# First full version of the ViT tower block in raw Bass: shifted-patch token embedding, single-chunk SSD attention, and a routed nine-expert FFN with hand-placed semaphores and PSUM banks

A Trainium2 kernel in raw Bass, reviewed for correctness before it was run.

## The reference

~~~python
import numpy as np
import jax
import jax.numpy as jnp
def _softmax(x, axis=-1):
    return jax.nn.softmax(x, axis=axis)
def _gelu(x):
    return jax.nn.gelu(x, approximate=True)
def _silu(x):
    return jax.nn.silu(x)
def _sigmoid(x):
    return jax.nn.sigmoid(x)
def _layernorm(x, axis=-1, eps=1e-05):
    m = jnp.mean(x, axis=axis, keepdims=True)
    v = jnp.var(x, axis=axis, keepdims=True)
    return (x - m) / jnp.sqrt(v + eps)
def _scatter_add(tgt, idx, src, axis=0):
    return tgt.at[idx].add(src)
def _segment_sum(src, seg, n):
    return jax.ops.segment_sum(src, seg, n)
kernel_name = 'mk_vit_tower_d1_tok_img768_r4_924ded'
def setup_inputs(seed: int=0):
    np.random.seed(seed)
    _w = jnp.asarray
    def _rec_inputs():
        import jax
        import jax.numpy as jnp
        _rk = jax.random.key(seed)
        x = -0.000348323 + 0.999952 * jax.random.normal(jax.random.fold_in(_rk, 1), (8, 3, 128, 128), jnp.float32)
        return x
    x = _rec_inputs()
    def _L0_tok_setup():
        import jax, jax.numpy as jnp
        import numpy as np
        PATCH = 16
        def _shifted_concat(x):
            B, C, H, W = x.shape
            xp = jnp.pad(x, ((0, 0), (0, 0), (1, 1), (1, 1)))
            right = xp[:, :, 1:1 + H, 0:W]
            left = xp[:, :, 1:1 + H, 2:2 + W]
            down = xp[:, :, 0:H, 1:1 + W]
            up = xp[:, :, 2:2 + H, 1:1 + W]
            return jnp.concatenate([x, right, left, down, up], axis=1)
        def _patchify(x, p):
            B, C, H, W = x.shape
            h, w = (H // p, W // p)
            x = x.reshape(B, C, h, p, w, p)
            x = x.transpose(0, 2, 4, 3, 5, 1)
            return x.reshape(B, h * w, p * p * C)
        def _layernorm(x, gamma, beta, eps=1e-05):
            mu = jnp.mean(x, axis=-1, keepdims=True)
            var = jnp.var(x, axis=-1, keepdims=True)
            return (x - mu) * jax.lax.rsqrt(var + eps) * gamma + beta
        key = jax.random.key(seed)
        k1, k2 = jax.random.split(key)
        B, H, W = (32, 96, 96)
        patch_dim = PATCH * PATCH * 15
        d_hidn = 192
        x = jax.random.normal(k1, (B, 3, H, W), dtype=jnp.float32)
        gamma = jnp.ones((patch_dim,), dtype=jnp.float32)
        beta = jnp.zeros((patch_dim,), dtype=jnp.float32)
        W_ = jax.random.normal(k2, (patch_dim, d_hidn), dtype=jnp.float32) * patch_dim ** (-0.5)
        b = jnp.zeros((d_hidn,), dtype=jnp.float32)
        return {'x': x, 'gamma': gamma, 'beta': beta, 'W': W_, 'b': b}
    _L0_tok_all = _L0_tok_setup()
    _L0_tok_in = {k: v for k, v in _L0_tok_all.items() if k in ('gamma', 'beta', 'W', 'b')}
    del _L0_tok_all
    def _L0_attn_setup():
        import jax, jax.numpy as jnp
        import numpy as np
        D_MODEL = 192
        D_STATE = 64
        D_CONV = 4
        EXPAND = 2
        HEADDIM = 64
        CHUNK = 64
        D_INNER = EXPAND * D_MODEL
        NHEADS = D_INNER // HEADDIM
        D_IN_PROJ = 2 * D_INNER + 2 * D_STATE + NHEADS
        CONV_DIM = D_INNER + 2 * D_STATE
        B_SZ = 8
        SEQ = 1024
        def _segsum(x):
            T = x.shape[-1]
            lower_strict = jnp.tril(jnp.ones((T, T), bool), -1)
            xe = jnp.where(lower_strict, x[..., :, None], 0.0)
            s = jnp.cumsum(xe, axis=-2)
            lower = jnp.tril(jnp.ones((T, T), bool), 0)
            return jnp.where(lower, s, -jnp.inf)
        def _ssd(x, A, B, C, chunk):
            b, L, h, p = x.shape
            c = L // chunk
            n = B.shape[-1]
            x = x.reshape(b, c, chunk, h, p)
            A = A.reshape(b, c, chunk, h).transpose(0, 3, 1, 2)
            B = B.reshape(b, c, chunk, 1, n)
            C = C.reshape(b, c, chunk, 1, n)
            A_cs = jnp.cumsum(A, axis=-1)
            Lmat = jnp.exp(_segsum(A))
            Y_diag = jnp.einsum('bclhn,bcshn,bhcls,bcshp->bclhp', C, B, Lmat, x)
            decay_states = jnp.exp(A_cs[..., -1:] - A_cs)
            states = jnp.einsum('bclhn,bhcl,bclhp->bchpn', B, decay_states, x)
            states = jnp.concatenate([jnp.zeros_like(states[:, :1]), states], axis=1)
            A_last = jnp.pad(A_cs[..., -1], ((0, 0), (0, 0), (1, 0)))
            decay_chunk = jnp.exp(_segsum(A_last))
            new_states = jnp.einsum('bhzc,bchpn->bzhpn', decay_chunk, states)
            states = new_states[:, :-1]
            Y_off = jnp.einsum('bclhn,bchpn,bhcl->bclhp', C, states, jnp.exp(A_cs))
            return (Y_diag + Y_off).reshape(b, L, h, p)
        key = jax.random.key(seed)
        ks = jax.random.split(key, 6)
        u = jax.random.normal(ks[0], (B_SZ, SEQ, D_MODEL), jnp.float32)
        W_in = jax.random.normal(ks[1], (D_IN_PROJ, D_MODEL), jnp.float32) / np.sqrt(D_MODEL).astype(np.float32)
        conv_w = jax.random.normal(ks[2], (CONV_DIM, 1, D_CONV), jnp.float32) / np.sqrt(D_CONV).astype(np.float32)
        conv_b = jnp.zeros((CONV_DIM,), jnp.float32)
        dt_bias = jax.random.uniform(ks[3], (NHEADS,), jnp.float32, -4.0, 1.0)
        A_log = jnp.full((NHEADS,), -np.log(2.0), jnp.float32)
        D_param = jnp.ones((NHEADS,), jnp.float32)
        norm_w = jnp.ones((D_INNER,), jnp.float32)
        W_out = jax.random.normal(ks[4], (D_MODEL, D_INNER), jnp.float32) / np.sqrt(D_INNER).astype(np.float32)
        return dict(u=u, W_in=W_in, conv_w=conv_w, conv_b=conv_b, dt_bias=dt_bias, A_log=A_log, D_param=D_param, norm_w=norm_w, W_out=W_out)
    _L0_attn_all = _L0_attn_setup()
    _L0_attn_in = {k: v for k, v in _L0_attn_all.items() if k in ('W_in', 'conv_w', 'conv_b', 'dt_bias', 'A_log', 'D_param', 'norm_w', 'W_out')}
    del _L0_attn_all
    def _L0_ffn_setup():
        import jax, jax.numpy as jnp
        import numpy as np
        D_MODEL = 192
        D_FF = 768
        N_EXPERTS = 9
        key = jax.random.key(seed)
        ks = jax.random.split(key, 7)
        scale = 0.02
        return {'x': jax.random.normal(ks[0], (2, 256, D_MODEL), jnp.float32), 'Ws': jax.random.normal(ks[1], (D_MODEL, N_EXPERTS), jnp.float32) * scale, 'bs': jnp.zeros((N_EXPERTS,), jnp.float32), 'W1': jax.random.normal(ks[2], (N_EXPERTS, D_MODEL, D_FF), jnp.float32) * scale, 'b1': jnp.zeros((N_EXPERTS, D_FF), jnp.float32), 'W2': jax.random.normal(ks[3], (N_EXPERTS, D_FF, D_MODEL), jnp.float32) * scale, 'b2': jnp.zeros((N_EXPERTS, D_MODEL), jnp.float32)}
    _L0_ffn_all = _L0_ffn_setup()
    _L0_ffn_in = {k: v for k, v in _L0_ffn_all.items() if k in ('Ws', 'bs', 'W1', 'b1', 'W2', 'b2')}
    del _L0_ffn_all
    return {'x': x, 'L0_tok_gamma': _L0_tok_in['gamma'], 'L0_tok_beta': _L0_tok_in['beta'], 'L0_tok_W': _L0_tok_in['W'], 'L0_tok_b': _L0_tok_in['b'], 'L0_attn_W_in': _L0_attn_in['W_in'], 'L0_attn_conv_w': _L0_attn_in['conv_w'], 'L0_attn_conv_b': _L0_attn_in['conv_b'], 'L0_attn_dt_bias': _L0_attn_in['dt_bias'], 'L0_attn_A_log': _L0_attn_in['A_log'], 'L0_attn_D_param': _L0_attn_in['D_param'], 'L0_attn_norm_w': _L0_attn_in['norm_w'], 'L0_attn_W_out': _L0_attn_in['W_out'], 'L0_ffn_Ws': _L0_ffn_in['Ws'], 'L0_ffn_bs': _L0_ffn_in['bs'], 'L0_ffn_W1': _L0_ffn_in['W1'], 'L0_ffn_b1': _L0_ffn_in['b1'], 'L0_ffn_W2': _L0_ffn_in['W2'], 'L0_ffn_b2': _L0_ffn_in['b2']}
def reference(x, L0_tok_gamma, L0_tok_beta, L0_tok_W, L0_tok_b, L0_attn_W_in, L0_attn_conv_w, L0_attn_conv_b, L0_attn_dt_bias, L0_attn_A_log, L0_attn_D_param, L0_attn_norm_w, L0_attn_W_out, L0_ffn_Ws, L0_ffn_bs, L0_ffn_W1, L0_ffn_b1, L0_ffn_W2, L0_ffn_b2):
    import jax
    import jax.numpy as jnp
    def _L0_tok_ref(x, gamma, beta, W, b):
        import jax, jax.numpy as jnp
        import numpy as np
        PATCH = 16
        def _shifted_concat(x):
            B, C, H, W = x.shape
            xp = jnp.pad(x, ((0, 0), (0, 0), (1, 1), (1, 1)))
            right = xp[:, :, 1:1 + H, 0:W]
            left = xp[:, :, 1:1 + H, 2:2 + W]
            down = xp[:, :, 0:H, 1:1 + W]
            up = xp[:, :, 2:2 + H, 1:1 + W]
            return jnp.concatenate([x, right, left, down, up], axis=1)
        def _patchify(x, p):
            B, C, H, W = x.shape
            h, w = (H // p, W // p)
            x = x.reshape(B, C, h, p, w, p)
            x = x.transpose(0, 2, 4, 3, 5, 1)
            return x.reshape(B, h * w, p * p * C)
        def _layernorm(x, gamma, beta, eps=1e-05):
            mu = jnp.mean(x, axis=-1, keepdims=True)
            var = jnp.var(x, axis=-1, keepdims=True)
            return (x - mu) * jax.lax.rsqrt(var + eps) * gamma + beta
        xs = _shifted_concat(x)
        tokens = _patchify(xs, PATCH)
        normed = _layernorm(tokens, gamma, beta)
        return jnp.einsum('bnd,de->bne', normed, W) + b
    def _L0_attn_ref(u, W_in, conv_w, conv_b, dt_bias, A_log, D_param, norm_w, W_out):
        import jax, jax.numpy as jnp
        import numpy as np
        D_MODEL = 192
        D_STATE = 64
        D_CONV = 4
        EXPAND = 2
        HEADDIM = 64
        CHUNK = 64
        D_INNER = EXPAND * D_MODEL
        NHEADS = D_INNER // HEADDIM
        D_IN_PROJ = 2 * D_INNER + 2 * D_STATE + NHEADS
        CONV_DIM = D_INNER + 2 * D_STATE
        B_SZ = 8
        SEQ = 1024
        def _segsum(x):
            T = x.shape[-1]
            lower_strict = jnp.tril(jnp.ones((T, T), bool), -1)
            xe = jnp.where(lower_strict, x[..., :, None], 0.0)
            s = jnp.cumsum(xe, axis=-2)
            lower = jnp.tril(jnp.ones((T, T), bool), 0)
            return jnp.where(lower, s, -jnp.inf)
        def _ssd(x, A, B, C, chunk):
            b, L, h, p = x.shape
            c = L // chunk
            n = B.shape[-1]
            x = x.reshape(b, c, chunk, h, p)
            A = A.reshape(b, c, chunk, h).transpose(0, 3, 1, 2)
            B = B.reshape(b, c, chunk, 1, n)
            C = C.reshape(b, c, chunk, 1, n)
            A_cs = jnp.cumsum(A, axis=-1)
            Lmat = jnp.exp(_segsum(A))
            Y_diag = jnp.einsum('bclhn,bcshn,bhcls,bcshp->bclhp', C, B, Lmat, x)
            decay_states = jnp.exp(A_cs[..., -1:] - A_cs)
            states = jnp.einsum('bclhn,bhcl,bclhp->bchpn', B, decay_states, x)
            states = jnp.concatenate([jnp.zeros_like(states[:, :1]), states], axis=1)
            A_last = jnp.pad(A_cs[..., -1], ((0, 0), (0, 0), (1, 0)))
            decay_chunk = jnp.exp(_segsum(A_last))
            new_states = jnp.einsum('bhzc,bchpn->bzhpn', decay_chunk, states)
            states = new_states[:, :-1]
            Y_off = jnp.einsum('bclhn,bchpn,bhcl->bclhp', C, states, jnp.exp(A_cs))
            return (Y_diag + Y_off).reshape(b, L, h, p)
        b, L, _ = u.shape
        zxbcdt = u @ W_in.T
        z = zxbcdt[..., :D_INNER]
        xBC = zxbcdt[..., D_INNER:D_INNER + CONV_DIM]
        dt = jax.nn.softplus(zxbcdt[..., D_INNER + CONV_DIM:] + dt_bias)
        xBC = jax.lax.conv_general_dilated(xBC.transpose(0, 2, 1), conv_w, window_strides=(1,), padding=[(D_CONV - 1, 0)], dimension_numbers=('NCH', 'OIH', 'NCH'), feature_group_count=CONV_DIM)
        xBC = jax.nn.silu(xBC.transpose(0, 2, 1) + conv_b)
        x = xBC[..., :D_INNER].reshape(b, L, NHEADS, HEADDIM)
        Bm = xBC[..., D_INNER:D_INNER + D_STATE][:, :, None, :]
        Cm = xBC[..., D_INNER + D_STATE:][:, :, None, :]
        A = -jnp.exp(A_log)
        Y = _ssd(x * dt[..., None], A * dt, Bm, Cm, CHUNK)
        y = Y + x * D_param[:, None]
        y = y.reshape(b, L, D_INNER)
        y = y * jax.nn.silu(z)
        y = y * jax.lax.rsqrt(jnp.mean(y * y, axis=-1, keepdims=True) + 1e-05) * norm_w
        return y @ W_out.T
    def _L0_ffn_ref(x, Ws, bs, W1, b1, W2, b2):
        import jax, jax.numpy as jnp
        import numpy as np
        D_MODEL = 192
        D_FF = 768
        N_EXPERTS = 9
        B, S, d = x.shape
        xt = x.reshape(-1, d)
        route_prob = jax.nn.softmax(xt @ Ws + bs, axis=-1)
        p = jnp.max(route_prob, axis=-1)
        routes = jnp.argmax(route_prob, axis=-1)
        h = jax.nn.gelu(jnp.einsum('td,edf->tef', xt, W1) + b1, approximate=False)
        out = jnp.einsum('tef,efd->ted', h, W2) + b2
        common = out[:, 0, :]
        sel = jnp.take_along_axis(out, routes[:, None, None], axis=1)[:, 0, :]
        scaling = (p / jax.lax.stop_gradient(p))[:, None]
        pe = p[:, None]
        final = jnp.where((routes == 0)[:, None], common * scaling, pe * sel + (1.0 - pe) * common)
        return final.reshape(B, S, d)
    h = _L0_tok_ref(x, L0_tok_gamma, L0_tok_beta, L0_tok_W, L0_tok_b)
    h = h + _L0_attn_ref(_layernorm(h, axis=-1), L0_attn_W_in, L0_attn_conv_w, L0_attn_conv_b, L0_attn_dt_bias, L0_attn_A_log, L0_attn_D_param, L0_attn_norm_w, L0_attn_W_out)
    h = h + _L0_ffn_ref(_layernorm(h, axis=-1), L0_ffn_Ws, L0_ffn_bs, L0_ffn_W1, L0_ffn_b1, L0_ffn_W2, L0_ffn_b2)
    return h
_drawn_inputs = setup_inputs
def setup_inputs(seed=0):
    import zlib
    import numpy as np
    out = dict(_drawn_inputs(seed))
    spreads = {'L0_tok_gamma': (1.0, 0.2),
     'L0_tok_beta': (0.0, 0.1),
     'L0_tok_b': (0.0, 0.1),
     'L0_attn_conv_b': (0.0, 0.1),
     'L0_attn_A_log': (-0.6931471824645996, 0.2),
     'L0_attn_D_param': (1.0, 0.2),
     'L0_attn_norm_w': (1.0, 0.2),
     'L0_ffn_bs': (0.0, 0.8),
     'L0_ffn_b1': (0.0, 0.471),
     'L0_ffn_b2': (0.0, 0.1)}
    factors = {'L0_ffn_Ws': 4.034}
    for name, (base, spread) in spreads.items():
        noise = np.random.default_rng([zlib.crc32(name.encode()), seed]).standard_normal(out[name].shape)
        drawn = base * np.exp(spread * noise) if base else spread * noise
        out[name] = jnp.asarray(drawn.astype(out[name].dtype))
    for name, factor in factors.items():
        out[name] = (out[name] * factor).astype(out[name].dtype)
    return out
~~~

## The kernel

A first version; none has passed the check yet.

The kernel computes the whole tower for 512 tokens in one launch, in fp32, with all weights resident in SBUF. The patch LayerNorm is folded into the embedding matmul through gamma-weighted weights and sum columns. The 64-token sequences are handled as one SSD chunk by a masked matmul, and every expert is evaluated and combined with a routing coefficient. Five engines run concurrently, and eight PSUM banks and one SBUF arena are reused from phase to phase under explicit semaphores.

~~~python
import concourse.bass as bass
from concourse import mybir
from contextlib import ExitStack
FP32 = mybir.dt.float32
I32 = mybir.dt.int32
ALU = mybir.AluOpType
ACT = mybir.ActivationFunctionType
AX = mybir.AxisListType
P = 128
TOKENS, D = 512, 192
TILES = TOKENS // P
IMGS, SEQ = 8, 64
PATCH, CH = 16, 3
SHIFTS = 5
FEATS = PATCH * PATCH * CH * SHIFTS
EXT = PATCH + 2
KT = 8
DH = D // 2
DI, DS, NH, HD = 384, 64, 6, 64
NC4 = (DI + 2 * DS) // P
TAPS = 4
XB = (0, 1, 2, 0)
YB = (3, 1, 2, 0)
NE, FF = 9, 768
FC = FF // P
EPS = 1e-5
MAGIC = 0x5F3759DF
C_ID, C_STRICT, C_CUM = 0, P, 2 * P
C_MULT = 3 * P
C_IOTA = C_MULT + KT
C_N = C_IOTA + NE
V_GAMMA, V_BETA = 0, SHIFTS * KT
V_TOKB = 2 * SHIFTS * KT
V_CW = V_TOKB + D
V_CB = V_CW + NC4 * TAPS
V_DTB = V_CB + NC4
V_ALOG = V_DTB + NH
V_DPAR = V_ALOG + NH
V_NW = V_DPAR + NH
V_BS = V_NW + DI // P
V_B1 = V_BS + NE
V_N = V_B1 + NE * FC
def vit_tower(nc, xT_d, wtok_d, const_d, vec_d, win_d, wout_d, ws_d, b2_d, w1_d, w2_d, out_d):
    ctx = ExitStack()
    with ctx:
        def sb(name, shape, dt=FP32):
            return ctx.enter_context(nc.sbuf_tensor(name, shape, dt))
        def sem(name):
            return ctx.enter_context(nc.semaphore(name))
        cst = sb("cst", [P, C_N])
        vec = sb("vec", [P, V_N])
        win = sb("win", [DH, 2, 2 * DI + 2 * DS + NH])
        wout = sb("wout", [P, DI // P, D])
        ws = sb("ws", [DH, 2, NE])
        b2 = sb("b2", [NE, D])
        w1 = sb("w1", [DH, NE, 2, FF])
        w2 = sb("w2", [P, NE, FC, D])
        ones = sb("ones", [P, P])
        arena = sb("arena", [P, 14352])
        place = [0]
        def view(*dims):
            n = 1
            for d in dims:
                n *= d
            a = arena[:, place[0]:place[0] + n]
            place[0] += n
            if len(dims) == 2:
                a = a.rearrange("p (a b) -> p a b", b=dims[1])
            if len(dims) == 3:
                a = a.rearrange("p (a b c) -> p a b c", b=dims[1], c=dims[2])
            return a
        wtok = view(KT, SHIFTS, D)
        xT = view(KT, TOKENS)
        wc = view(KT, D + 1)
        xT2 = view(2, TOKENS)
        place[0] = 0
        acc = view(NC4, TOKENS)
        xs = view(DI // P, TOKENS)
        Bt = view(TOKENS)
        Ct = view(TOKENS)
        zs = view(TILES, DI)
        segr = view(2, NH, P)
        E = view(2, NH, P)
        x_tm = view(TILES, DI)
        xdt = view(TILES, DI)
        xD = view(TILES, DI)
        GTm = view(TILES, P)
        place[0] = 0
        hT = view(FC, TOKENS)
        csc = sb("csc", [P, 2 * D])
        h = sb("h", [P, TILES, D])
        u = sb("u", [P, TILES, D])
        uT = sb("uT", [DH, 2, TOKENS])
        yzT = sb("yzT", [P, TILES, DI])
        coefT = sb("coefT", [NE, TOKENS])
        mv = sb("mv", [P, TILES, 2])
        bns = sb("bns", [P, TILES, 6])
        bna = sb("bna", [P, TILES, 2])
        var = sb("var", [P, TILES])
        rs_i = sb("rs_i", [P, TILES], I32)
        rs_y = sb("rs_y", [P, TILES])
        rs_t = sb("rs_t", [P, TILES])
        nmr = sb("nmr", [P, TILES])
        dtx = sb("dtx", [P, TILES, NH])
        dta = sb("dta", [P, TILES, NH])
        dt = sb("dt", [P, TILES, NH])
        adt = sb("adt", [P, TILES, NH])
        ea = sb("ea", [P, NH])
        ss = sb("ss", [P, TILES])
        sq = sb("sq", [P, DI])
        lg = sb("lg", [P, TILES, NE])
        ex = sb("ex", [P, TILES, NE])
        oh = sb("oh", [P, TILES, NE])
        coef = sb("coef", [P, TILES, NE])
        m4 = sb("m4", [P, TILES])
        p4 = sb("p4", [P, TILES])
        s4 = sb("s4", [P, TILES])
        ps = ctx.enter_context(nc.psum_tensor("ps", [P, 8, 512], FP32))
        ident = cst[:, C_ID:C_ID + P]
        strict = cst[:, C_STRICT:C_STRICT + P]
        cum = cst[:, C_CUM:C_CUM + P]
        iota = cst[:, C_IOTA:C_IOTA + NE]
        XC0 = DI + NH
        s_cst, s_vec, s_win, s_wout, s_small = (sem(n) for n in ("s_cst", "s_vec", "s_win", "s_wout", "s_small"))
        s_x = [sem(f"s_x{i}") for i in range(4)]
        s_wt = [sem(f"s_wt{t}") for t in range(KT)]
        s_w1 = [sem(f"s_w1_{e}") for e in range(NE)]
        s_w2 = [sem(f"s_w2_{e}") for e in range(NE)]
        s_ones, s_wc, s_mult, s_sq = sem("s_ones"), sem("s_wc"), sem("s_mult"), sem("s_sq")
        s_sqd, s_tok = sem("s_sqd"), sem("s_tok")
        s_u, s_ut, s_utc = sem("s_u"), sem("s_ut"), sem("s_utc")
        s_xbc, s_z, s_cv0, s_cv, s_xs = (sem(n) for n in ("s_xbc", "s_z", "s_cv0", "s_cv", "s_xs"))
        s_dtx, s_sp, s_ea, s_zs, s_adt = (sem(n) for n in ("s_dtx", "s_sp", "s_ea", "s_zs", "s_adt"))
        s_segr, s_seg, s_E, s_gt, s_gtm = (sem(n) for n in ("s_segr", "s_seg", "s_E", "s_gt", "s_gtm"))
        s_xt, s_xtm, s_xD, s_xdt, s_M = (sem(n) for n in ("s_xt", "s_xtm", "s_xD", "s_xdt", "s_M"))
        s_y, s_yz, s_ss, s_yt, s_ytc, s_o = (sem(n) for n in ("s_y", "s_yz", "s_ss", "s_yt", "s_ytc", "s_o"))
        s_wo, s_u2, s_u2t, s_u2c, s_lg = (sem(n) for n in ("s_wo", "s_u2", "s_u2t", "s_u2c", "s_lg"))
        s_lgs, s_ex, s_coef, s_ct, s_ctc = (sem(n) for n in ("s_lgs", "s_ex", "s_coef", "s_ct", "s_ctc"))
        s_b2o, s_hid, s_gel, s_eo, s_acc, s_out = (sem(n) for n in ("s_b2o", "s_hid", "s_gel", "s_eo", "s_acc", "s_out"))
        c_dve, c_act, c_pool = sem("c_dve"), sem("c_act"), sem("c_pool")
        block = ctx.enter_context(nc.Block())
        @block.sync
        def _(sp):
            sp.dma_start(vec[:], vec_d).then_inc(s_vec, 16)
            for t in range(KT):
                sp.dma_start(wtok[:, t], wtok_d[t]).then_inc(s_wt[t], 16)
            sp.dma_start(win[:], win_d).then_inc(s_win, 16)
            sp.dma_start(wout[:], wout_d).then_inc(s_wout, 16)
            sp.dma_start(ws[:], ws_d).then_inc(s_small, 16)
            sp.dma_start(b2[:], b2_d).then_inc(s_small, 16)
            for e in range(NE):
                sp.dma_start(w1[:, e], w1_d[e]).then_inc(s_w1[e], 16)
                sp.dma_start(w2[:, e], w2_d[e]).then_inc(s_w2[e], 16)
            for i in range(TILES):
                sp.wait_ge(s_acc, TILES * (NE + 1) - TILES + i + 1)
                sp.dma_start(out_d[i * P:(i + 1) * P, :], h[:, i]).then_inc(s_out, 16)
            sp.wait_ge(s_out, 16 * TILES)
        @block.gpsimd
        def _(pool):
            pool.memset(ones[:], 1.0).then_inc(s_ones, 1)
            pool.wait_ge(s_vec, 16)
            pool.wait_ge(s_wout, 16)
            for c in range(DI // P):
                pool.tensor_scalar(wout[:, c], wout[:, c], vec[:, V_NW + c:V_NW + c + 1], None,
                                   ALU.mult).then_inc(s_wo, 1)
            pool.wait_ge(s_cst, 16)
            for i in range(TILES):
                pool.wait_ge(s_adt, 1)
                if i >= 2:
                    pool.wait_ge(s_seg, i - 1)
                a = adt[:, i, :].unsqueeze(2).to_broadcast([P, NH, P])
                c = cum.unsqueeze(1).to_broadcast([P, NH, P])
                pool.tensor_tensor(segr[:, i % 2], c, a, ALU.mult).then_inc(s_segr, 1)
            for i in range(TILES):
                pool.wait_ge(s_xtm, i + 1)
                dpar = vec[:, V_DPAR:V_DPAR + NH].unsqueeze(2).to_broadcast([P, NH, HD])
                x3 = x_tm[:, i].rearrange("p (h d) -> p h d", d=HD)
                o3 = xD[:, i].rearrange("p (h d) -> p h d", d=HD)
                pool.tensor_tensor(o3, x3, dpar, ALU.mult).then_inc(s_xD, 1)
        @block.scalar
        def _(act):
            done = [0]
            def link(ins):
                done[0] += 1
                ins.then_inc(c_act, 1)
                act.wait_ge(c_act, done[0])
            act.dma_start(cst[:], const_d).then_inc(s_cst, 16)
            for g in range(KT // 2):
                act.dma_start(xT[:, 2 * g:2 * g + 2], xT_d[:, 2 * g:2 * g + 2]).then_inc(s_x[g], 16)
            for t in range(KT):
                act.wait_ge(s_x[t // 2], 16)
                if t >= 2:
                    act.wait_ge(s_sqd, t - 1)
                act.activation(xT2[:, t % 2], xT[:, t], ACT.Square).then_inc(s_sq, 1)
            act.wait_ge(s_vec, 16)
            act.activation(ea[:], vec[:, V_ALOG:V_ALOG + NH], ACT.Exp).then_inc(s_ea, 1)
            act.wait_ge(s_ut, 2)
            act.activation(uT[:, 0], ps[0:DH, 5], ACT.Copy).then_inc(s_utc, 1)
            for n in range(NC4):
                c = (n + 3) % NC4
                act.wait_ge(s_xbc, n + 1)
                act.activation(acc[:, c], ps[:, c], ACT.Identity,
                               bias=vec[:, V_CB + c:V_CB + c + 1],
                               scale=vec[:, V_CW + c * TAPS + TAPS - 1:V_CW + c * TAPS + TAPS]).then_inc(s_cv0, 1)
            act.wait_ge(s_dtx, 1)
            link(act.activation(dta[:], dtx[:], ACT.Abs))
            link(act.activation(dta[:], dta[:], ACT.Exp, scale=-1.0))
            act.activation(dta[:], dta[:], ACT.Ln, bias=1.0).then_inc(s_sp, 1)
            for i in range(TILES):
                act.activation(zs[:, i], ps[:, 4 + i, 0:DI], ACT.Silu).then_inc(s_zs, 1)
            for n in range(NC4):
                c = (n + 3) % NC4
                act.wait_ge(s_cv, n + 1)
                if c == 3:
                    act.activation(Bt[0:DS, :], acc[0:DS, c], ACT.Silu).then_inc(s_xs, 1)
                    act.activation(Ct[0:DS, :], acc[DS:P, c], ACT.Silu).then_inc(s_xs, 1)
                else:
                    act.activation(xs[:, c], acc[:, c], ACT.Silu).then_inc(s_xs, 1)
            def decay(i):
                act.wait_ge(s_seg, i + 1)
                if i >= 2:
                    act.wait_ge(s_y, i - 1)
                b = 4 + 2 * (i % 2)
                act.activation(E[:, i % 2].rearrange("p (g h) l -> p g (h l)", g=2), ps[:, b:b + 2, 0:DI],
                               ACT.Exp).then_inc(s_E, 1)
            decay(0)
            decay(1)
            for i in range(TILES):
                act.wait_ge(s_xt, i + 1)
                act.activation(x_tm[:, i], ps[:, XB[i], 0:DI], ACT.Copy).then_inc(s_xtm, 1)
            decay(2)
            decay(3)
            for i in range(TILES):
                act.wait_ge(s_yz, i + 1)
                if i:
                    act.wait_ge(s_ss, i)
                act.activation(sq[:], x_tm[:, i], ACT.Square, accum_out=ss[:, i:i + 1]).then_inc(s_ss, 1)
                act.wait_ge(s_yt, i + 1)
                act.activation(yzT[:, i], ps[:, 4 + i, 0:DI], ACT.Copy).then_inc(s_ytc, 1)
            act.wait_ge(s_u2t, 2)
            act.activation(uT[:, 0], ps[0:DH, 4], ACT.Copy).then_inc(s_u2c, 1)
            act.wait_ge(s_lgs, 1)
            act.activation(ex[:], lg[:], ACT.Exp).then_inc(s_ex, 1)
            act.wait_ge(s_ct, 1)
            act.activation(coefT[:], ps[0:NE, 7], ACT.Copy).then_inc(s_ctc, 1)
            for e in range(NE):
                for f in range(FC):
                    n = e * FC + f
                    act.wait_ge(s_hid, n + 1)
                    if e >= 1 and f == 0:
                        act.wait_ge(s_eo, TILES * e)
                    act.activation(hT[:, f], ps[:, n % 2], ACT.Gelu,
                                   bias=vec[:, V_B1 + n:V_B1 + n + 1]).then_inc(s_gel, 1)
        @block.vector
        def _(dve):
            done = [0]
            def link(ins):
                done[0] += 1
                ins.then_inc(c_dve, 1)
                dve.wait_ge(c_dve, done[0])
            def rsqrt(v, y):
                link(dve.tensor_scalar(rs_i[:], v.bitcast(I32), 1, None, ALU.logical_shift_right))
                link(dve.tensor_scalar(y.bitcast(I32), rs_i[:], -1.0, float(MAGIC), ALU.mult, ALU.add))
                for _ in range(3):
                    link(dve.tensor_tensor(rs_t[:], y, y, ALU.mult))
                    link(dve.tensor_tensor(rs_t[:], rs_t[:], v, ALU.mult))
                    link(dve.tensor_scalar(rs_t[:], rs_t[:], -0.5, 1.5, ALU.mult, ALU.add))
                    link(dve.tensor_tensor(y, y, rs_t[:], ALU.mult))
            def layernorm():
                for i in range(TILES):
                    link(dve.bn_stats(bns[:, i], h[:, i]))
                for i in range(TILES):
                    link(dve.bn_aggr(bna[:, i], bns[:, i]))
                link(dve.tensor_scalar(var[:], bna[:, :, 1], EPS, None, ALU.add))
                rsqrt(var[:], rs_y[:])
                link(dve.scalar_tensor_tensor(nmr[:], bna[:, :, 0], -1.0, rs_y[:], ALU.mult, ALU.mult))
            dve.wait_ge(s_cst, 16)
            dve.tensor_copy(wc[:, :, D], cst[:, C_MULT:C_MULT + KT]).then_inc(s_mult, 1)
            dve.wait_ge(s_vec, 16)
            for t in range(KT):
                dve.wait_ge(s_wt[t], 16)
                for s in range(SHIFTS):
                    g = vec[:, V_GAMMA + s * KT + t:V_GAMMA + s * KT + t + 1]
                    if s == 0:
                        link(dve.tensor_scalar(wc[:, t, 0:D], wtok[:, t, s], g, None, ALU.mult))
                    elif s < SHIFTS - 1:
                        link(dve.scalar_tensor_tensor(wc[:, t, 0:D], wtok[:, t, s], g, wc[:, t, 0:D], ALU.mult, ALU.add))
                    else:
                        dve.scalar_tensor_tensor(wc[:, t, 0:D], wtok[:, t, s], g, wc[:, t, 0:D],
                                                 ALU.mult, ALU.add).then_inc(s_wc, 1)
            dve.wait_ge(s_tok, 1)
            link(dve.tensor_copy(csc[:, 0:D], ps[:, 4, 0:D]))
            link(dve.tensor_tensor(csc[:, D:2 * D], ps[:, 4, D:2 * D], vec[:, V_TOKB:V_TOKB + D], ALU.add))
            link(dve.tensor_scalar(mv[:], ps[:, 0:TILES, D:D + 2], 1.0 / FEATS, None, ALU.mult))
            link(dve.tensor_tensor(var[:], mv[:, :, 0], mv[:, :, 0], ALU.mult))
            link(dve.tensor_tensor(var[:], mv[:, :, 1], var[:], ALU.subtract))
            link(dve.tensor_scalar(var[:], var[:], 0.0, EPS, ALU.max, ALU.add))
            rsqrt(var[:], rs_y[:])
            link(dve.scalar_tensor_tensor(nmr[:], mv[:, :, 0], -1.0, rs_y[:], ALU.mult, ALU.mult))
            for i in range(TILES):
                link(dve.scalar_tensor_tensor(h[:, i], csc[:, 0:D], nmr[:, i:i + 1], csc[:, D:2 * D], ALU.mult, ALU.add))
                link(dve.scalar_tensor_tensor(h[:, i], ps[:, i, 0:D], rs_y[:, i:i + 1], h[:, i], ALU.mult, ALU.add))
            layernorm()
            for i in range(TILES):
                dve.tensor_scalar(u[:, i], h[:, i], rs_y[:, i:i + 1], nmr[:, i:i + 1],
                                  ALU.mult, ALU.add).then_inc(s_u, 1)
            dve.wait_ge(s_ut, 2)
            dve.tensor_copy(uT[:, 1], ps[0:DH, 6]).then_inc(s_utc, 1)
            dve.wait_ge(s_z, TILES)
            dtb = vec[:, V_DTB:V_DTB + NH].unsqueeze(1).to_broadcast([P, TILES, NH])
            dve.tensor_tensor(dtx[:], ps[:, 4:8, DI:DI + NH], dtb, ALU.add).then_inc(s_dtx, 1)
            dve.wait_ge(s_sp, 1)
            dve.wait_ge(s_ea, 1)
            link(dve.scalar_tensor_tensor(dt[:], dtx[:], 0.0, dta[:], ALU.max, ALU.add))
            eab = ea[:].unsqueeze(1).to_broadcast([P, TILES, NH])
            dve.scalar_tensor_tensor(adt[:], dt[:], -1.0, eab, ALU.mult, ALU.mult).then_inc(s_adt, 1)
            for n in range(NC4):
                c = (n + 3) % NC4
                dve.wait_ge(s_cv0, n + 1)
                for k in range(1, TAPS):
                    w = vec[:, V_CW + c * TAPS + TAPS - 1 - k:V_CW + c * TAPS + TAPS - k]
                    a3 = acc[:, c].rearrange("p (b l) -> p b l", l=SEQ)[:, :, k:]
                    p3 = ps[:, c].rearrange("p (b l) -> p b l", l=SEQ)[:, :, 0:SEQ - k]
                    ins = dve.scalar_tensor_tensor(a3, p3, w, a3, ALU.mult, ALU.add)
                    if k < TAPS - 1:
                        link(ins)
                    else:
                        ins.then_inc(s_cv, 1)
            dve.wait_ge(s_gt, 1)
            cumb = cum.unsqueeze(1).to_broadcast([P, TILES, P])
            link(dve.tensor_tensor(GTm[:], ps[:, 3].rearrange("p (t l) -> p t l", l=P), cumb, ALU.mult))
            def mix(i):
                dve.wait_ge(s_E, i + 1)
                g = GTm[:, i].unsqueeze(1).to_broadcast([P, NH, P])
                dve.tensor_tensor(E[:, i % 2], E[:, i % 2], g, ALU.mult).then_inc(s_M, 1)
                dve.wait_ge(s_xtm, i + 1)
                x3 = x_tm[:, i].rearrange("p (h d) -> p h d", d=HD)
                o3 = xdt[:, i].rearrange("p (h d) -> p h d", d=HD)
                dve.tensor_tensor(o3, x3, dt[:, i].unsqueeze(2).to_broadcast([P, NH, HD]), ALU.mult).then_inc(s_xdt, 1)
            def gate(i):
                dve.wait_ge(s_y, i + 1)
                dve.wait_ge(s_xD, i + 1)
                link(dve.tensor_tensor(xD[:, i], ps[:, YB[i], 0:DI], xD[:, i], ALU.add))
                dve.wait_ge(s_zs, TILES)
                dve.tensor_tensor(x_tm[:, i], xD[:, i], zs[:, i], ALU.mult).then_inc(s_yz, 1)
            mix(0)
            mix(1)
            gate(0)
            mix(2)
            gate(1)
            mix(3)
            gate(2)
            gate(3)
            dve.wait_ge(s_ss, TILES)
            link(dve.tensor_scalar(var[:], ss[:], 1.0 / DI, EPS, ALU.mult, ALU.add))
            rsqrt(var[:], rs_y[:])
            for i in range(TILES):
                dve.wait_ge(s_o, i + 1)
                link(dve.scalar_tensor_tensor(h[:, i], ps[:, YB[i], 0:D], rs_y[:, i:i + 1], h[:, i], ALU.mult, ALU.add))
            layernorm()
            for i in range(TILES):
                dve.tensor_scalar(u[:, i], h[:, i], rs_y[:, i:i + 1], nmr[:, i:i + 1],
                                  ALU.mult, ALU.add).then_inc(s_u2, 1)
            dve.wait_ge(s_u2t, 2)
            dve.tensor_copy(uT[:, 1], ps[0:DH, 5]).then_inc(s_u2c, 1)
            dve.wait_ge(s_lg, 1)
            bsb = vec[:, V_BS:V_BS + NE].unsqueeze(1).to_broadcast([P, TILES, NE])
            iob = iota.unsqueeze(1).to_broadcast([P, TILES, NE])
            def wide(a):
                return a.unsqueeze(2).to_broadcast([P, TILES, NE])
            link(dve.tensor_tensor(lg[:], ps[:, 6, 0:TILES * NE].rearrange("p (t e) -> p t e", e=NE), bsb, ALU.add))
            link(dve.tensor_reduce(m4[:], lg[:], AX.X, ALU.max))
            dve.tensor_tensor(lg[:], lg[:], wide(m4[:]), ALU.subtract).then_inc(s_lgs, 1)
            dve.wait_ge(s_lgs, 1)
            link(dve.tensor_scalar(oh[:], lg[:], 0.0, -float(NE), ALU.is_equal, ALU.mult))
            link(dve.tensor_tensor(oh[:], oh[:], iob, ALU.add))
            link(dve.tensor_reduce(m4[:], oh[:], AX.X, ALU.min))
            link(dve.tensor_scalar(m4[:], m4[:], float(NE), None, ALU.add))
            link(dve.tensor_tensor(oh[:], iob, wide(m4[:]), ALU.is_equal))
            dve.wait_ge(s_ex, 1)
            link(dve.tensor_reduce(s4[:], ex[:], AX.X, ALU.add))
            link(dve.reciprocal(p4[:], s4[:]))
            link(dve.tensor_tensor(coef[:], oh[:], wide(p4[:]), ALU.mult))
            link(dve.tensor_scalar(s4[:], p4[:], -1.0, 1.0, ALU.mult, ALU.add))
            dve.tensor_tensor(coef[:, :, 0], coef[:, :, 0], s4[:], ALU.add).then_inc(s_coef, 1)
            for i in range(TILES):
                dve.wait_ge(s_b2o, i + 1)
                dve.tensor_tensor(h[:, i], h[:, i], ps[:, 2 + i % 2, 0:D], ALU.add).then_inc(s_acc, 1)
            for e in range(NE):
                for i in range(TILES):
                    dve.wait_ge(s_eo, TILES * e + i + 1)
                    dve.wait_ge(s_acc, TILES * e + i + 1)
                    dve.scalar_tensor_tensor(h[:, i], ps[:, 2 + i, 0:D], coef[:, i, e:e + 1], h[:, i],
                                             ALU.mult, ALU.add).then_inc(s_acc, 1)
        @block.tensor
        def _(pe):
            mm = pe.matmul
            pe.wait_ge(s_ones, 1)
            pe.wait_ge(s_vec, 16)
            pe.wait_ge(s_mult, 1)
            for t in range(KT):
                pe.wait_ge(s_wt[t], 16)
                for s in range(SHIFTS):
                    b = vec[:, V_BETA + s * KT + t:V_BETA + s * KT + t + 1].to_broadcast([P, P])
                    mm(ps[:, 4, D:2 * D], b, wtok[:, t, s], start=(t == 0 and s == 0),
                       stop=(t == KT - 1 and s == SHIFTS - 1), skip_group_check=True)
                pe.wait_ge(s_wc, t + 1)
                mm(ps[:, 4, 0:D], ones[:], wc[:, t, 0:D], start=False, stop=(t == KT - 1), skip_group_check=True)
                pe.wait_ge(s_x[t // 2], 16)
                for i in range(TILES):
                    mm(ps[:, i, 0:D + 1], xT[:, t, i * P:(i + 1) * P], wc[:, t], start=(t == 0),
                       stop=(t == KT - 1), skip_group_check=True)
                pe.wait_ge(s_sq, t + 1)
                for i in range(TILES):
                    last = mm(ps[:, i, D + 1:D + 2], xT2[:, t % 2, i * P:(i + 1) * P], wc[:, t, D:D + 1],
                              start=False, stop=(t == KT - 1), skip_group_check=True)
                last.then_inc(s_sqd, 1)
                if t == KT - 1:
                    mm(ps[:, 7, 0:1], ones[:, :], ones[:, 0:1], start=True, stop=True).then_inc(s_tok, 1)
            def turn(src, produced, banks, turned):
                for i in range(TILES):
                    pe.wait_ge(produced, i + 1)
                    for k in range(2):
                        last = pe.transpose(ps[0:DH, banks[k], i * P:(i + 1) * P],
                                            src[:, i, k * DH:(k + 1) * DH], ident)
                last.then_inc(turned, 2)
            pe.wait_ge(s_cst, 16)
            turn(u, s_u, (5, 6), s_ut)
            pe.wait_ge(s_utc, 2)
            pe.wait_ge(s_win, 16)
            for n in range(NC4):
                c = (n + 3) % NC4
                for k in range(2):
                    last = mm(ps[:, c], win[:, k, XC0 + c * P:XC0 + (c + 1) * P], uT[:, k],
                              start=(k == 0), stop=(k == 1))
                last.then_inc(s_xbc, 1)
            for i in range(TILES):
                for k in range(2):
                    last = mm(ps[:, 4 + i, 0:XC0], uT[:, k, i * P:(i + 1) * P], win[:, k, 0:XC0],
                              start=(k == 0), stop=(k == 1))
                last.then_inc(s_z, 1)
            def segments(i):
                pe.wait_ge(s_segr, i + 1)
                pe.wait_ge(s_zs, TILES)
                if i >= 2:
                    pe.wait_ge(s_E, i - 1)
                for g in range(2):
                    last = mm(ps[:, 4 + 2 * (i % 2) + g, 0:DI], strict,
                              segr[:, i % 2, 3 * g:3 * g + 3].rearrange("p h l -> p (h l)"), start=True, stop=True)
                last.then_inc(s_seg, 1)
            def ssd(i):
                pe.wait_ge(s_M, i + 1)
                pe.wait_ge(s_xdt, i + 1)
                pe.wait_ge(s_xtm, TILES)
                for n in range(NH):
                    last = mm(ps[:, YB[i], n * HD:(n + 1) * HD], E[:, i % 2, n], xdt[:, i, n * HD:(n + 1) * HD],
                              start=True, stop=True)
                last.then_inc(s_y, 1)
            def turn_y(i):
                pe.wait_ge(s_yz, i + 1)
                pe.wait_ge(s_E, 3 if i < 2 else 4)
                for c in range(DI // P):
                    last = pe.transpose(ps[:, 4 + i, c * P:(c + 1) * P], x_tm[:, i, c * P:(c + 1) * P], ident)
                last.then_inc(s_yt, 1)
            pe.wait_ge(s_xs, 2)
            for i in range(TILES):
                r = slice(i * P, (i + 1) * P)
                last = mm(ps[:, 3, r], Bt[0:DS, r], Ct[0:DS, r], start=True, stop=True)
            last.then_inc(s_gt, 1)
            segments(0)
            segments(1)
            pe.wait_ge(s_xs, NC4 + 1)
            for i in range(TILES):
                if i == 3:
                    pe.wait_ge(s_xtm, 1)
                for c in range(DI // P):
                    last = pe.transpose(ps[:, XB[i], c * P:(c + 1) * P], xs[:, c, i * P:(i + 1) * P], ident)
                last.then_inc(s_xt, 1)
            ssd(0)
            segments(2)
            ssd(1)
            segments(3)
            turn_y(0)
            ssd(2)
            turn_y(1)
            ssd(3)
            turn_y(2)
            turn_y(3)
            pe.wait_ge(s_wo, DI // P)
            for i in range(TILES):
                pe.wait_ge(s_ytc, i + 1)
                for c in range(DI // P):
                    last = mm(ps[:, YB[i], 0:D], yzT[:, i, c * P:(c + 1) * P], wout[:, c],
                              start=(c == 0), stop=(c == DI // P - 1))
                last.then_inc(s_o, 1)
            turn(u, s_u2, (4, 5), s_u2t)
            pe.wait_ge(s_u2c, 2)
            pe.wait_ge(s_small, 32)
            for i in range(TILES):
                for k in range(2):
                    last = mm(ps[:, 6, i * NE:(i + 1) * NE], uT[:, k, i * P:(i + 1) * P], ws[:, k],
                              start=(k == 0), stop=(k == 1))
            last.then_inc(s_lg, 1)
            pe.wait_ge(s_coef, 1)
            for i in range(TILES):
                last = pe.transpose(ps[0:NE, 7, i * P:(i + 1) * P], coef[:, i], ident)
            last.then_inc(s_ct, 1)
            pe.wait_ge(s_ctc, 1)
            for i in range(TILES):
                if i >= 2:
                    pe.wait_ge(s_acc, i - 1)
                mm(ps[:, 2 + i % 2, 0:D], coefT[:, i * P:(i + 1) * P], b2[:], start=True, stop=True).then_inc(s_b2o, 1)
            for e in range(NE):
                pe.wait_ge(s_w1[e], 16)
                for f in range(FC):
                    n = e * FC + f
                    if n >= 2:
                        pe.wait_ge(s_gel, n - 1)
                    for k in range(2):
                        last = mm(ps[:, n % 2], w1[:, e, k, f * P:(f + 1) * P], uT[:, k],
                                  start=(k == 0), stop=(k == 1))
                    last.then_inc(s_hid, 1)
                pe.wait_ge(s_w2[e], 16)
                for i in range(TILES):
                    pe.wait_ge(s_acc, TILES * e + i + 1)
                    for f in range(FC):
                        if i == 0:
                            pe.wait_ge(s_gel, e * FC + f + 1)
                        last = mm(ps[:, 2 + i, 0:D], hT[:, f, i * P:(i + 1) * P], w2[:, e, f],
                                  start=(f == 0), stop=(f == FC - 1))
                    last.then_inc(s_eo, 1)
def kernel(**inputs):
    import numpy as np
    import concourse.bacc as bacc
    from concourse.bass_utils import run_bass_kernel_spmd
    a = {k: np.asarray(v) for k, v in inputs.items()}
    def wrap(rows):
        full = np.zeros((KT * P,) + rows.shape[1:], rows.dtype)
        full[:rows.shape[0]] = rows
        return np.moveaxis(full.reshape((KT, P) + rows.shape[1:]), 1, 0)
    xp = np.pad(a["x"], ((0, 0), (0, 0), (1, 1), (1, 1)))
    n = a["x"].shape[2] // PATCH
    cut = np.stack([xp[:, :, PATCH * i:PATCH * i + EXT, PATCH * j:PATCH * j + EXT]
                    for i in range(n) for j in range(n)], 1)
    xT = wrap(cut.transpose(3, 2, 4, 0, 1).reshape(EXT * CH * EXT, TOKENS))
    offset = [(1, 1), (1, 0), (1, 2), (0, 1), (2, 1)]
    def spread(v):
        v = v.reshape((PATCH, PATCH, SHIFTS, CH) + v.shape[1:])
        out = np.zeros((SHIFTS, EXT, CH, EXT) + v.shape[4:], v.dtype)
        for s, (r, c) in enumerate(offset):
            out[s, r:r + PATCH, :, c:c + PATCH] = np.swapaxes(v[:, :, s], 1, 2)
        out = np.moveaxis(out, 0, 3)
        return wrap(out.reshape((EXT * CH * EXT, SHIFTS) + v.shape[4:]))
    wtok = np.ascontiguousarray(spread(a["L0_tok_W"]).swapaxes(0, 1))
    gamma = spread(a["L0_tok_gamma"]).transpose(0, 2, 1).reshape(P, SHIFTS * KT)
    beta = spread(a["L0_tok_beta"]).transpose(0, 2, 1).reshape(P, SHIFTS * KT)
    def rows(v):
        return np.broadcast_to(v.reshape(1, -1), (P, v.size))
    def cols(v):
        v = v.reshape(-1, P, v.size // v.shape[0])
        return v.transpose(1, 0, 2).reshape(P, -1)
    vec = np.concatenate([gamma, beta, rows(a["L0_tok_b"]),
                          cols(a["L0_attn_conv_w"].reshape(-1, TAPS)), cols(a["L0_attn_conv_b"]),
                          rows(a["L0_attn_dt_bias"]), rows(a["L0_attn_A_log"]), rows(a["L0_attn_D_param"]),
                          cols(a["L0_attn_norm_w"]), rows(a["L0_ffn_bs"]), cols(a["L0_ffn_b1"].reshape(-1))], 1)
    w_in = a["L0_attn_W_in"].T
    z_end, xbc_end = DI, DI + DI + 2 * DS
    win = np.concatenate([w_in[:, :z_end], w_in[:, xbc_end:], w_in[:, z_end:xbc_end]], 1)
    win = win.reshape(2, DH, -1).transpose(1, 0, 2)
    wout = a["L0_attn_W_out"].T.reshape(DI // P, P, D).transpose(1, 0, 2)
    ws = a["L0_ffn_Ws"].reshape(2, DH, NE).transpose(1, 0, 2)
    w1 = a["L0_ffn_W1"].reshape(NE, 2, DH, FF).transpose(0, 2, 1, 3)
    w2 = a["L0_ffn_W2"].reshape(NE, FC, P, D).transpose(0, 2, 1, 3)
    k, m = np.arange(P)[:, None], np.arange(P)[None, :]
    same = k // SEQ == m // SEQ
    seen = np.zeros((EXT, CH, EXT), np.float32)
    for r, c in offset:
        seen[r:r + PATCH, :, c:c + PATCH] += 1
    const = np.concatenate([k == m, same & (k > m), same & (k <= m), wrap(seen.reshape(-1)),
                            np.broadcast_to(np.arange(NE), (P, NE))], 1).astype(np.float32)
    data = dict(xT=xT, wtok=wtok, const=const, vec=vec, win=win, wout=wout, ws=ws, b2=a["L0_ffn_b2"], w1=w1, w2=w2)
    nc = bacc.Bacc("TRN2", target_bir_lowering=False, num_devices=1)
    arrays, args = {}, []
    for name, v in data.items():
        arrays[name + "_dram"] = np.ascontiguousarray(v)
        args.append(nc.dram_tensor(name + "_dram", v.shape, mybir.dt.from_np(v.dtype), kind="ExternalInput").ap())
    args.append(nc.dram_tensor("out", (TOKENS, D), FP32, kind="ExternalOutput").ap())
    vit_tower(nc, *args)
    r = run_bass_kernel_spmd(nc, [arrays], core_ids=[0])
    return r.results[0]["out"].reshape(IMGS, SEQ, D)
~~~

## The check

The check is the build for the chip, then a run in the instruction-level simulator with its race detector on. The run must end, and the outputs must be finite and agree with the reference within bounds. The ways it can end:

A. it passes
B. a data race: two accesses to the same memory (SBUF, PSUM or DRAM) that nothing orders, a PSUM bank conflict among them
C. a semaphore race: a wait that different increments can meet, or an increment or clear that is not ordered with a wait and can change what the wait sees
D. deadlock or hang: instructions wait on each other for ever, whether the build finds the cycle, the simulator stops, or the run times out
E. NaN or inf turns up in an output or on the way
F. wrong values: finite, but they differ from the reference by more than the check allows
G. a read of memory that was never written or still holds another tile's data, or an access out of bounds
H. the build refuses the kernel: no space, an operand or instruction that the hardware rules do not allow, or a check of the builder such as low-precision accumulation
I. the chip stops the program with an error

## The review, before the run

**Space and layout.** The arena views end at 14344, 14336 and 3072 of 14352 columns. SBUF totals about 190 KB per partition, under the roughly 208 KiB the Trainium skill's SBUF page gives as usable. `ps` is exactly eight banks. `vec` sums to 376 columns and `const` to 401, matching `V_N` and `C_N`. `spread`, `wrap`, `cols`, and the `win` order (z, dt, xBC) agree with the slices that read them.

**Token phase.** Bank 4 opens with one `start=True`. The `ones` product then uses `start=False` on cleared columns, so it overwrites first and adds later. Column `D+1` of banks 0–3 works the same way. `xT2` is guarded by `s_sqd >= t-1`. `s_tok` comes after every accumulation.

**Arena reuse.** `acc`, `zs`, `segr`, `E`, `xdt`, `xD` and `GTm` overwrite `wtok`, `xT`, `wc` and `xT2`. Each first write follows a chain through `s_u`, `s_xbc`, `s_z` or `s_adt`, so all earlier reads are finished. `hT` over `acc` and `xs` is also ordered.

**Attention banks.**
- Conv: `s_cv0` orders ACT before DVE on each bank, and `s_xs >= 2` or `>= 5` frees the banks for PE.
- Banks 4–7: dtx, then zs (`s_dtx`), then segments (`s_zs`), then decay (`s_seg`), then `turn_y` (`s_E` 3 or 4). All are ordered.
- `XB`/`YB`: `s_xtm >= 1` protects bank 0, and `s_M` protects bank 3 after GTm.
- The interleaving of `mix`, `gate`, `ssd`, `segments` and `decay` has no wait cycle when walked in each engine's order.

**Same-engine hazards.** Dependent DVE and ACT instructions go through `link` or a semaphore round trip. `sq` waits on `s_ss`. `h[:, i]` in the expert loop waits on `s_acc`.

**Semaphore totals.** `s_utc`, `s_u2c`, `s_small` and `s_out` have several incrementers, but every wait is for the full total. `s_acc` reaches 40 and the output waits are 37–40.

**Numerics.** The rsqrt seed loses low bits, but three Newton steps repair it. Softplus is the stable form, and the segment sums are non-positive where kept. Route 0 gives coefficient p + (1 − p) = 1. The initial SSD state is zero, so Y_off vanishes.

**Least trusted place: the handover from the b2 stage to expert 0.** The b2 stage uses two banks for four tiles:
`mm(ps[:, 2 + i % 2, 0:D], coefT[...], b2[:] ...)`.
So bank 2 holds tiles 0 and 2, and bank 3 holds tiles 1 and 3. DVE's read for tile 2 raises `s_acc` to 3, and its read for tile 3 raises it to 4.

Expert outputs use one bank per tile, `ps[:, 2 + i, 0:D]`, guarded by
`pe.wait_ge(s_acc, TILES * e + i + 1)`.
- For e ≥ 1 that names the previous expert's read of the same bank, which is right.
- For e = 0, i = 0, PE waits only for `s_acc >= 1` before writing bank 2. The last reader of bank 2 is b2 tile 2, which needs 3.
- For e = 0, i = 1, PE waits for 2 before writing bank 3, and the last reader needs 4.

No other edge supplies the order. PE's strongest earlier wait on `s_acc` is 2, in the b2 loop. `s_gel` comes from ACT, which in expert 0 waits only on `s_hid` from PE. `s_w1` and `s_w2` come from loads that wait on nothing.

In time, the twelve hidden matmuls of 512 columns probably let DVE finish first, so the values may well be right. But a PE write and a DVE read of the same bank are unordered, and the Trainium skill's PSUM page says such an overlap is a collision that the hardware does not arbitrate. Waiting for `s_acc >= TILES` before expert 0's outputs would close it.

**Residual doubts.** `then_inc(turned, 2)` on a compute instruction, `bn_aggr` on a single six-column record, and the zero-step stationary operand could each be refused at build. A detector that credits a wait with every increment seen so far would miss the race.

Chances: A 0.17, B 0.66, C 0.02, D 0.02, E 0.01, F 0.04, G 0.01, H 0.06, I 0.01.

Forecast: B

## The result

The version failed with a data race.

~~~text
PsumBankConflict: PSUM bank conflict (core 0): PE WRITE(ps) and the earlier DVE READ(ps) both use PSUM bank 2, partitions 0-31, and nothing orders them: the earlier instruction is DVE instruction #195 and engine PE is only synchronized with DVE instructions through #194. Two engines may not access one 2048-byte PSUM bank within the same 32-partition quadrant at the same time, reads included and whether or not their bytes overlap (here partitions 0-127 on DVE and 0-127 on PE): the bank is one single-ported RAM per partition and the hardware does not arbitrate. On trn2 the NEFF runs to completion and NRT reports TRAINIUM_NC_ERROR_TYPE_PSUM_COLLISION (NRT_EXEC_COMPLETED_WITH_ERR, code 1004), a colliding read can return corrupted data and a colliding Activation or DVE write is mostly dropped; measured for every pairing of a PE write, an Activation read or write and a DVE read or write in one block, clean across quadrants and across banks. Order the two with a semaphore wait, or put them on different banks. (neuron-cc's scheduler fences such pairs, in a pass concourse does not run; Tile serializes the accesses to each PSUM bank.)
Prior Instruction I-739 : DVE TensorTensor wait:S[s_b2o]>=3 out=[dt.float32@h_set+384:[[768, 128], [1, 192]]] in=[dt.float32@h_set+384:[[768, 128], [1, 192]], dt.float32@ps_set+1024:[[4096, 128], [1, 192]]] op=AluOpType.add  update:S[s_acc]++1
Current Instruction I-1195 :  PE Matmult wait:S[s_gel]>=1 out=[dt.float32@ps_set+1024:[[4096, 128], [1, 192]]] in=[dt.float32@w2_set:[[10368, 128], [1, 192]], dt.float32@arena_set:[[14352, 128], [1, 128]]] start_tensor_calc=True stop_tensor_calc=False tile_size=(128, 128) tile_position=(0, 0) 
~~~

## The repair

A later version passed the same check. Against the failing version:

~~~diff
--- before.py
+++ after.py
@@ -522,7 +522,7 @@
                     last.then_inc(s_hid, 1)
                 pe.wait_ge(s_w2[e], 16)
                 for i in range(TILES):
-                    pe.wait_ge(s_acc, TILES * e + i + 1)
+                    pe.wait_ge(s_acc, TILES * e + i + 1 if e else TILES)
                     for f in range(FC):
                         if i == 0:
                             pe.wait_ge(s_gel, e * FC + f + 1)
~~~

## Why

**The fault.** Two loops on PE use the same PSUM banks with different bank maps. The b2 stage writes four tiles into two banks:

`mm(ps[:, 2 + i % 2, 0:D], coefT[:, i * P:(i + 1) * P], b2[:], start=True, stop=True).then_inc(s_b2o, 1)`

Tiles 0 and 2 go to bank 2, and tiles 1 and 3 go to bank 3. DVE adds each tile into `h[:, i]`, and each add raises `s_acc` by 1. Bank 2 is therefore free of readers at `s_acc` = 3, and bank 3 at 4.

The expert loop gives each tile its own bank, `ps[:, 2 + i, 0:D]`, and guards it with `pe.wait_ge(s_acc, TILES * e + i + 1)`. From expert 1 on, the count is right. Value `4e + i + 1` is the four b2 adds, the `4(e - 1)` adds of the experts before the previous one, and the previous expert's adds through tile i. That last add is the previous reader of bank `2 + i`.

For expert 0 the previous users are the b2 tiles, and the formula no longer names the last reader:

- i = 0 writes bank 2 after `s_acc >= 1`; the last reader needs 3.
- i = 1 writes bank 3 after `s_acc >= 2`; the last reader needs 4.
- i = 2 and i = 3 write banks 4 and 5, which b2 never used. Their last readers, the second `uT` copies, are covered by `pe.wait_ge(s_u2c, 2)`.

**How the message arises.** The prior instruction waits `S[s_b2o]>=3`, writes `h_set+384` (384 / 192 = tile 2) and reads `ps_set+1024` (1024 / 512 = bank 2). It is the b2 add for i = 2.

The current instruction writes the same bank. It waits `S[s_gel]>=1` and reads offset 0 of both `w2_set` and `arena_set`, so it is expert 0, i = 0, f = 0.

PE's strongest wait on `s_acc` before it is `pe.wait_ge(s_acc, i - 1)` at i = 3 of the b2 loop, which is 2. That covers the add for tile 1. The add for tile 2 comes next, which fits "only synchronized with DVE instructions through #194" against #195.

The hidden matmuls and Gelus in between add no edge. ACT in expert 0 waits only on `s_hid` from PE, and its earlier waits reach DVE no later than the `s_coef` write.

**The repair.** The one changed line waits for `TILES` when e is 0. PE now sees all four b2 adds before any expert output, so banks 2 and 3 both have no pending reader. At i = 0 this adds the missing edge for bank 2, and because PE runs in order it also covers bank 3 at i = 1. At i = 2 and i = 3 it asks for nothing new.

It is a cure, since the wait names the event that frees the banks. It cannot close a cycle: the b2 adds wait only on `s_b2o`, which PE raised earlier in its own stream, and PE has already waited for `s_coef`, DVE's increment just before them. Experts 1 to 8 keep their old values. The later version passed the same check with this line alone changed.

**What is not settled.** The check stopped at bank 2. That bank 3 at i = 1 is unordered in the same way follows from the counts and was not seen in a run. Whether the DVE read and the PE write would really have overlapped in time is not shown either, nor are the values the failing version would have produced.

## On a chip

The order is truly missing, so a run on a chip could go wrong whenever the DVE add of b2 tile 2 is still reading bank 2 as PE writes it: the Trainium skill's PSUM page says such a collision is not arbitrated, mostly gives the reader wrong data and lets the run finish with status 1004. Six groups of hidden matmuls stand between the b2 matmuls and that write in PE's stream, so the overlap may be rare; nothing shown measures that.

## The review in hindsight

The review was right on cause and letter. The deciding step was to write out the bank of each b2 tile and set the last reader's `s_acc` value beside the wait: "PE waits only for `s_acc >= 1` before writing bank 2. The last reader of bank 2 is b2 tile 2, which needs 3."

It then closed the side routes, noting that "PE's strongest earlier wait on `s_acc` is 2" and that `s_gel` comes from ACT, which in expert 0 waits only on PE. The tool's "through #194" says the same. Its proposed fix, waiting for `s_acc >= TILES` before expert 0's outputs, is the repair that passed.

The residual build doubts, `then_inc(turned, 2)`, `bn_aggr` on one record and the zero-step stationary operand, did not stop the later version, in which those lines are unchanged.

## What to carry to other kernels

When one phase hands PSUM banks to the next under a different tile-to-bank map, tabulate for each bank the semaphore value of the last access by another engine and compare it with the waits that stand before the new phase's first write to that bank. A wait formula that is right in the steady state, such as `TILES * e + i + 1`, must be evaluated separately for the first trip, where the previous user is another loop. Work between the two accesses is not an order: look for a wait, direct or through other engines, that cannot be met before the reader has finished.
